# Two-layer transformer with rotary attention, top-k attention and gated feed-forward

A Trainium2 kernel in raw Bass, and a series of changes to it. Each change is traced through the code, then its result is given.

The kernel runs two layers over 1024 tokens in raw engine programs ordered by named semaphores; the second attention keeps the 128 highest-scoring keys per query. There, SP loads `qst` (two slots) and `kst` (two halves) from `rope_scratch` for 16 half-tiles `x`, and PE writes scores into a ring of four PSUM banks guarded by `ring_full` and `ring_free`. DVE copies them to `S1`, refines a threshold from ACT's sign counts, marks the keys above it, and takes eight values from each of two lists into `best`. `cut` forms `st["tau"]` from these lists, and `resolve` searches `S1` directly when the total of `flag_row` is not `RESOLVED`. Pool negates `kst[64:112]` for the lists and normalises `P1`, which PE transposes in `values`.

## The inputs

The reference program's inputs, by name, type and shape:

~~~text
L0_attn_x: float32 [2, 512, 512]
L0_attn_wq: float32 [512, 4096]
L0_attn_wk: float32 [512, 1024]
L0_attn_wv: float32 [512, 1024]
L0_attn_wo: float32 [4096, 512]
L0_ffn_w1: float32 [1792, 512]
L0_ffn_mean_w1: float32 [1792, 512]
L0_ffn_w2: float32 [512, 1792]
L0_ffn_mean_w2: float32 [512, 1792]
L0_ffn_w3: float32 [1792, 512]
L0_ffn_mean_w3: float32 [1792, 512]
L1_attn_Wq: float32 [512, 512]
L1_attn_Wk: float32 [128, 512]
L1_attn_Wv: float32 [128, 512]
L1_attn_Wo: float32 [512, 512]
L1_ffn_Wg: float32 [1376, 512]
L1_ffn_Wu: float32 [1376, 512]
L1_ffn_Wd: float32 [512, 1376]
L1_ffn_ag: float32 [1376]
L1_ffn_au: float32 [1376]
L1_ffn_ad: float32 [512]
~~~

## The kernel

This version passes the check below. Parts that the changes do not touch are left out, as marked.

~~~python
import math
from contextlib import ExitStack
import numpy as np
import concourse.bass as bass
from concourse import mybir
F32 = mybir.dt.float32
F32R = mybir.dt.float32r
ALU = mybir.AluOpType
ACT = mybir.ActivationFunctionType
AX = mybir.AxisListType
P = 128
D = 512
DC = D // P
BATCH, SEQ = 2, 512
TOK = BATCH * SEQ
TT = TOK // P
QT = SEQ // P
KVH0, G0, HD0 = 8, 4, 128
SCALE0 = float(HD0) ** -0.5
WQ0, WK0, WV0, WO0 = 0, 2048, 2560, 3072
WCOLS = 5120
KVH1, G1, HD1 = 8, 4, 16
SCALE1 = 0.25
TOPK = 128
RESOLVED = P * 16
WINDOW = 15
SIDE = (WINDOW + 1) // 2
AIM = TOPK
BIG = 2.0 ** 126
NONE = 99.0
ROUNDS = 4
PRIOR = 8.0
ACC_OF = (0, 1, 0, 2)
INT0, INT1 = 1792, 1376
NT0 = INT0 // P
NT1 = -(-INT1 // P)
FCOLS = 3 * D
MCH = 448
NEG = -3.4028234663852886e38
DROPPED = -1.6e38
TAKEN = -3.0e38
EPS = 1e-5
SPLIT_PASSES = ((0, 0), (0, 1), (1, 0))
def build_kernel(nc, x, attn0_w, ffn0_w, mean_w, attn1_w, ffn1_w, ad_rows, quant, consts, rope0, rope1, out):
    ctx = ExitStack()
    with ctx:
        def sem(name):
            return ctx.enter_context(nc.semaphore(name))
        with nc.sbuf_tensor("XT", [P, 8192], F32R) as XT:
            pass
        XT1 = ctx.enter_context(nc.sbuf_tensor("XT1", [P, 4096], F32R))
        SG = ctx.enter_context(nc.sbuf_tensor("SG", [P, 8192], mybir.dt.bfloat16))
        AF = ctx.enter_context(nc.sbuf_tensor("AF", [P, 19300], F32))
        with nc.sbuf_tensor("AR", [P, 25600], F32R) as AR:
            pass
        AR1 = ctx.enter_context(nc.sbuf_tensor("AR1", [P, 10240], F32R))
        BF = ctx.enter_context(nc.sbuf_tensor("BF", [P, 15360], F32))
        PS = ctx.enter_context(nc.psum_tensor("PS", [P, 8, 512], F32))
        scr = nc.dram_tensor("rope_scratch", (BATCH, 5, 2, P, SEQ), F32, kind="Internal").ap()
        def f32(view):
            return view.bitcast(F32)
        y = AF[:, 0:4096].rearrange("p (t d) -> p t d", t=TT)
        ident = AF[:, 4096:4224]
        sums = AF[:, 4228:4231]
        coeff = AF[:, 4232:4235]
# ... lines 66 to 104 left out
        V = AR[:, 20480:22528].rearrange("p (r s j k) -> p r s j k", r=2, s=2, j=QT)
        PT = AR[:, 22528:24576].rearrange("p (s j k) -> p s j k", s=2, j=2)
        OT = AR[:, 24576:25600].rearrange("p (s h k) -> p s h k", s=2, h=4)
# ... lines 108 to 158 left out
        def wait(eng, s, v):
            if isinstance(v, int) and v <= 0:
                return
            eng.wait_ge(s, v)
        def mm3(dst, lhs, rhs, n, flags=True, more=False, first=True):
            k = 0
            last = None
            for c in range(n):
                for a, m in SPLIT_PASSES:
                    last = nc.tensor.matmul(dst, lhs(a, c), rhs(m, c), start=(first and k == 0),
                                            stop=(k == 3 * n - 1 and not more))
                    k += 1
            return last
        def names(tag, *ns):
            return {n: sem(f"{tag}_{n}") for n in ns}
# ... lines 174 to 187 left out
        def turn_dve(dve, k, t):
            dve.wait_ge(T["high"], TT * k + t + 1)
            nc.vector.tensor_tensor(xT[:, 1, :, t * P:(t + 1) * P],
                                    PS[:, t % 2, :].rearrange("p (c k) -> p c k", c=DC),
                                    f32(xT[:, 0, :, t * P:(t + 1) * P]), ALU.subtract).then_inc(T["low"], 1)
        def norm_stats(dve, k, place, t, sem_added, n_added):
            dve.wait_ge(sem_added, n_added)
            nc.vector.bn_stats(stats[:, t, :], y[:, t, :]).then_inc(N["stats"], 1)
            dve.wait_ge(N["stats"], TT * (k - 1) + place + 1)
            nc.vector.bn_aggr(mv[:, t, :], stats[:, t, :]).then_inc(N["aggr"], 1)
        def norm_dve(dve, k, turns=True, meanwhile=lambda: None):
            a, v = TT * (k - 1), 6 * (k - 1)
            dve.wait_ge(N["aggr"], a + TT)
            nc.vector.tensor_scalar(var, mv[:, :, 1], EPS, None, ALU.add).then_inc(N["var"], 1)
            meanwhile()
            dve.wait_ge(N["sqrt"], k)
# ... lines 204 to 208 left out
            dve.wait_ge(N["var"], v + 4)
            nc.vector.tensor_scalar(nwt, nwt, -0.5, 1.5, ALU.mult, ALU.add).then_inc(N["var"], 1)
            dve.wait_ge(N["var"], v + 5)
            nc.vector.tensor_tensor(rstd, rstd, nwt, ALU.mult).then_inc(N["var"], 1)
# ... lines 213 to 220 left out
        def norm_act(act, k):
            act.wait_ge(N["var"], 6 * (k - 1) + 1)
            nc.scalar.activation(sd, var, ACT.Sqrt).then_inc(N["sqrt"], 1)
        T = names("turn", "fed", "turned", "high", "low")
        N = names("norm", "stats", "aggr", "var", "sqrt")
# ... lines 226 to 230 left out
        NU = BATCH * QT
        def head_item(h):
            return 0 if h == 0 else h + 1
# ... lines 234 to 257 left out
        def split_lo(pool, A, kind, g, h=0):
            src, dst = w_piece(kind, h, A is not A0)
            pool.wait_ge(A[f"w{kind}_hi"], (4 * g + h if kind == "q" else g) + 1)
            nc.gpsimd.tensor_tensor(dst[:, 1], src, f32(dst[:, 0]), ALU.subtract).then_inc(A[f"w{kind}_lo"], 1)
        PIECES = {0: [("q", 0, 1), ("k", 0, 1)], 1: [("o", 0, 0)], 2: [("q", 1, 1), ("v", 0, 1)],
                  3: [("q", 2, 1)], 4: [("q", 3, 1)]}
        def upcoming(g, u, last_group):
            b, j = u // QT, (u + 1) % QT
            step = 1 if j > 0 else 2
            exists = not last_group or (b == 0 and j > 0)
            return 2 * g + b + step, (b + step) % 2, g + (b + step) // 2, j, exists
        def groups(eng, body):
            body(0, True, False)
            with eng.Fori(1, KVH0 - 1) as g:
                body(g, False, False)
            body(KVH0 - 1, False, True)
        def items0(bb, j):
            its = [(5 * bb + head_item(j), "q", j)]
            if j == 0:
                its.append((5 * bb + 1, "k", 0))
            return its
        def rope_act1(act, r, src, slot):
            act.wait_ge(R0["proj"], r + 1)
            wait(act, R0["rot"], r - 1)
            nc.scalar.activation(qs[0:64, slot, :], src[64:128, :], ACT.Copy)
            nc.scalar.activation(qs[64:128, slot, :], src[0:64, :], ACT.Copy).then_inc(R0["swap"], 1)
        def slot_of(k, b, j):
            return (5 * b + (1 if k == "k" else head_item(j))) % 2
        def src0(k):
            return PS[:, 6, :] if k == "q" else PS[:, 7, :]
        def dst0(k, b, j, s):
            return qT[:, b, s, j, :] if k == "q" else kT[:, b, s, :]
# ... lines 290 to 313 left out
        def pe_vturn(pe, bb):
            pe.wait_ge(A0["vcopy"], bb + 1)
            for j in range(QT):
                last = nc.tensor.transpose(PS[:, 7, j * P:(j + 1) * P], vtmp[:, j * P:(j + 1) * P], ident)
            last.then_inc(A0["vturned"], 1)
        def pe_attn0(pe):
# ... lines 320 to 348 left out
            def turn_p(n, i):
                pe.wait_ge(A0["pnorm"], n + 1)
                for kb in range(1 if i == 0 else 0, 2):
                    for h in range(G0):
# ... lines 353 to 386 left out
            def rope_hi(r, k, b, j):
                act.wait_ge(R0["rot"], r + 1)
                nc.scalar.activation(dst0(k, b, j, 0), rot, ACT.Copy).then_inc(R0["hi"], 1)
            def vcopy(bb):
                act.wait_ge(A0["vproj"], bb + 1)
                nc.scalar.activation(vtmp, PS[:, 7, :], ACT.Copy).then_inc(A0["vcopy"], 1)
            def v_hi(bb, b):
                act.wait_ge(A0["vturned"], bb + 1)
                nc.scalar.activation(V[:, b, 0], PS[:, 7, :].rearrange("p (j k) -> p j k", j=QT), ACT.Copy)\
                    .then_inc(A0["v_hi"], 1)
            def pt_hi(n, i):
                act.wait_ge(A0["turned"], n + 1)
                k0 = 1 if i == 0 else 0
                nc.scalar.activation(PT[:, 0, k0:2, :], PS[:, 2 + k0:4, :], ACT.Copy).then_inc(A0["pt_hi"], 1)
            def o_hi(n):
                act.wait_ge(A0["pv"], n + 1)
                nc.scalar.activation(OT[:, 0], PS[:, 4, :].rearrange("p (h k) -> p h k", h=4), ACT.Copy)\
                    .then_inc(A0["o_hi"], 1)
            def mean_abs(g, s):
                act.wait_ge(A0["mean_d"], 6 * g + s + 1)
                wait(act, A0["mean_sum"], 6 * (g - 1) + s + 1 + 1)
                nc.scalar.activation(mch[:, s % 2, 0, :], mch[:, s % 2, 0, :], ACT.Abs,
                                     accum_out=part[:, s:s + 1]).then_inc(A0["mean_abs"], 1)
# ... lines 410 to 462 left out
        def pool_attn0(pool):
            def rope_sin(r, slot):
                pool.wait_ge(R0["swap"], r + 1)
                nc.gpsimd.tensor_tensor(qs[:, slot, :], qs[:, slot, :], stab, ALU.mult).then_inc(R0["sin"], 1)
            def pnorm(n, i):
                pool.wait_ge(A0["rinv"], n + 1)
                k0 = 1 if i == 0 else 0
                sl = Sm[:, i % 2, :, k0 * P:256]
                nc.gpsimd.tensor_tensor(sl, sl, rinv[:, 0:4].unsqueeze(2).to_broadcast([P, G0, (2 - k0) * P]),
                                        ALU.mult).then_inc(A0["pnorm"], 1)
            def mean(g, s):
                pool.wait_ge(A0[f"mean_in{s % 2}"], 16 * (3 * g + s // 2 + 1))
                nc.gpsimd.tensor_tensor(mch[:, s % 2, 0, :], mch[:, s % 2, 0, :], mch[:, s % 2, 1, :],
                                        ALU.subtract).then_inc(A0["mean_d"], 1)
# ... lines 477 to 513 left out
        def dve_attn0(dve):
            def rope_cos(r, k):
                dve.wait_ge(R0["swap"], r + 1)
                wait(dve, R0["rot"], r)
                nc.vector.tensor_tensor(tcos, src0(k), ctab, ALU.mult).then_inc(R0["cos"], 1)
            def rope_rot(r, slot):
# ... lines 520 to 522 left out
                wait(dve, R0["lo"], r)
                nc.vector.tensor_tensor(rot, tcos, qs[:, slot, :], ALU.add).then_inc(R0["rot"], 1)
            def rope_lo(r, k, b, j):
                dve.wait_ge(R0["hi"], r + 1)
                nc.vector.tensor_tensor(dst0(k, b, j, 1), rot, f32(dst0(k, b, j, 0)), ALU.subtract)\
                    .then_inc(R0["lo"], 1)
            def v_lo(bb, b):
                dve.wait_ge(A0["v_hi"], bb + 1)
                nc.vector.tensor_tensor(V[:, b, 1], PS[:, 7, :].rearrange("p (j k) -> p j k", j=QT),
                                        f32(V[:, b, 0]), ALU.subtract).then_inc(A0["v_lo"], 1)
            def yadd(n, t):
                dve.wait_ge(A0["yproj"], n + 1)
                nc.vector.tensor_tensor(y[:, t, :], PS[:, 5, :], y[:, t, :], ALU.add).then_inc(A0["yadd"], 1)
            def pt_lo(n, i):
                dve.wait_ge(A0["pt_hi"], n + 1)
                k0 = 1 if i == 0 else 0
                nc.vector.tensor_tensor(PT[:, 1, k0:2, :], PS[:, 2 + k0:4, :], f32(PT[:, 0, k0:2, :]),
                                        ALU.subtract).then_inc(A0["pt_lo"], 1)
            def o_lo(n):
                dve.wait_ge(A0["o_hi"], n + 1)
                nc.vector.tensor_tensor(OT[:, 1], PS[:, 4, :].rearrange("p (h k) -> p h k", h=4), f32(OT[:, 0]),
                                        ALU.subtract).then_inc(A0["o_lo"], 1)
# ... lines 545 to 555 left out
            def body(g, first, last_group):
                for u in range(NU):
# ... lines 558 to 568 left out
                    nc.vector.tensor_tensor(Sm[:, u % 2, :, k0 * P:256], src,
                                            mask0[:, k0 * P:256].unsqueeze(1).to_broadcast([P, G0, (2 - k0) * P]),
                                            ALU.add).then_inc(A0["masked"], 1)
                    if not (first and u == 0):
                        pt_lo(n - 1, (u - 1) % QT)
# ... lines 574 to 584 left out
                    dve.wait_ge(A0["exp"], n + 1)
                    wait(dve, A0["pnorm"], n)
                    nc.vector.reciprocal(rinv[:, 0:4], rsum[:, 0:4]).then_inc(A0["rinv"], 1)
                    if its:
# ... lines 589 to 610 left out
            def mean(g, s):
                wait(sp, A0["mean_abs"], 6 * g + s - 1)
                sp.dma_start(mch[:, s % 2], mean_w[slice_at(6 * g + s)].rearrange("o p w k -> p (o w) k"))\
                    .then_inc(A0[f"mean_in{s % 2}"], 16)
            def slice_at(v):
                return bass.ds(v, 1)
# ... lines 617 to 634 left out
        def ffn_sems(tag):
            return names(tag, "raw0", "raw1", "d", "sign", "w", "w13_hi", "w13_lo", "w2_hi", "w2_lo", "gate", "silu", "h",
                         "h_hi", "h_lo", "down", "yadd", "ad")
# ... lines 638 to 668 left out
            def loaded(pool, j, s):
                n = 8 * (j + 2 - s)
                pool.wait_ge(F[f"raw{s}"], n)
# ... lines 672 to 685 left out
            def w2_lo(j, s):
                pool.wait_ge(F["w2_hi"], j + 1)
                nc.gpsimd.tensor_tensor(W2[:, s, 1], raww[:, s, 0, 1024:1536], f32(W2[:, s, 0]), ALU.subtract)\
                    .then_inc(F["w2_lo"], 1)
# ... lines 690 to 706 left out
        def ffn_sign(act, F, j, s):
            act.wait_ge(F["d"], j + 1)
            nc.scalar.activation(raww[:, s, 0], raww[:, s, 0], ACT.Sign).then_inc(F["sign"], 1)
        def ffn_w13_hi(act, F, j, s):
            act.wait_ge(F["w"], j + 1)
            wait(act, F["gate"], 2 * (j - 1))
            nc.scalar.activation(W13[:, s, 0].rearrange("p m c k -> p (m c k)"), raww[:, s, 0, 0:1024],
                                 ACT.Copy).then_inc(F["w13_hi"], 1)
# ... lines 715 to 721 left out
        def act_ffn(act, F, nt, diff):
            def sign(j, s):
                if diff:
                    ffn_sign(act, F, j, s)
            def w13_hi(j, s):
                ffn_w13_hi(act, F, j, s)
            def w2_hi(j, s):
                wait(act, F["down"], TT * (j - 1))
                nc.scalar.activation(W2[:, s, 0], raww[:, s, 0, 1024:1536], ACT.Copy).then_inc(F["w2_hi"], 1)
            def silu(j, b, tile_scale):
                act.wait_ge(F["gate"], 2 * j + b + 1)
                wait(act, F["h"], 2 * (j - 1) + b + 1)
                nc.scalar.activation(sg[:, b], PS[:, 2 * b, :], ACT.Silu, scale=tile_scale).then_inc(F["silu"], 1)
            def h_hi(j, s, b):
                act.wait_ge(F["h"], 2 * j + b + 1)
                wait(act, F["down"], TT * (j - 1))
                nc.scalar.activation(hT[:, s, 0, b * SEQ:(b + 1) * SEQ], hh[:, b], ACT.Copy).then_inc(F["h_hi"], 1)
            if not diff:
                w13_hi(0, 0)
# ... lines 741 to 753 left out
        def dve_ffn(dve, F, nt, diff, k):
            def combine(j, s):
                if diff:
                    ffn_combine(dve, F, j, s)
# ... lines 758 to 766 left out
            def yadd(j, t):
                dve.wait_ge(F["down"], TT * j + t + 1)
                nc.vector.tensor_tensor(y[:, t, :], PS[:, 4 + t % 4, :], y[:, t, :], ALU.add).then_inc(F["yadd"], 1)
            def body(j, s, first, last=False):
                h(j, s, 0)
# ... lines 772 to 811 left out
        NI = 5 * BATCH
        NB = 2 * TT
        TILES1 = [0, 1, 2, 3, 5, 6, 7, 4]
        def tile_of(x):
            n = x // 2
            i = TILES1[n] % QT if x < NB else 0
            return n, i, x % 2, (i + 1) * P
        def before(x):
            return sum(1 for v in range(x) if tile_of(v)[1] > 0)
        def stat_keys(i):
            return P * min(i, 2)
        def scored(x, h):
            return 16 * x + 32 * before(x - 1) + h
        def listed(x, h, side):
            return 16 * min(x + 2, NB) + 32 * before(x) + 2 * h + side
        def keys_read(x):
            return (listed(x, 15, 1) if tile_of(x)[1] > 0 else scored(x, 15)) + 1
        def tcount(x, q, kb):
            return sum(4 * (tile_of(v)[1] + 1) for v in range(x)) + q * (tile_of(x)[1] + 1) + kb
        def sp_attn1(sp):
            assert NT0 % 2 == 0 and WO0 == 2 * FCOLS
            sp.wait_ge(F0["w2_lo"], NT0 - 1)
            sp.dma_start(raw[:, 0:WO0], attn1_w[:, 0:WO0]).then_inc(A1["raw_qkv"], 16)
            sp.wait_ge(F0["yadd"], TT * NT0)
            sp.dma_start(raw[:, WO0:WCOLS], attn1_w[:, WO0:WCOLS]).then_inc(A1["raw_wo"], 16)
            sp.dma_start(AF[:, rope1_at:rope1_at + 1024], rope1).then_inc(A1["tables"], 16)
            sp.dma_start(ztab, quant[:, 0:6]).then_inc(A1["mask"], 16)
            sp.dma_start(at_tau, quant[:, 8:24]).then_inc(A1["mask"], 16)
            sp.dma_start(at_gap, quant[:, 24:40]).then_inc(A1["mask"], 16)
            sp.dma_start(bigs, consts[:, 896:1536]).then_inc(A1["mask"], 16)
            sp.dma_start(mask0[:, 0:P], consts[:, 768:896]).then_inc(A1["mask"], 16)
            for r in range(NI):
                b, j = r // 5, r % 5
                sp.wait_ge(R1["lo"], r + 1)
                for s in range(2):
                    sp.dma_start(scr[b, j, s], f32(rq[:, r % 2, s, :])).then_inc(A1[f"stored{r % 2}"], 16)
            sp.wait_ge(A1["v"], TT)
            for s in range(2):
                sp.wait_ge(A1[f"stored{s}"], 16 * NI)
            for x in range(NB):
                n, i, hf, W = tile_of(x)
                b = n // QT
                if x >= 2:
                    sp.wait_ge(A1["ring_full"], keys_read(x - 2))
                if n % QT == 0:
                    for low in (0, 64):
                        for a, s in enumerate((0, 1, 0)):
                            src = scr[b, 4, s].rearrange("(c h) t -> c h t", c=HD1)
                            sp.dma_start(f32(kst[low + a * HD1:low + (a + 1) * HD1, 4 * hf:4 * hf + 4]),
                                         src[:, 4 * hf:4 * hf + 4]).then_inc(A1[f"kst{hf}"], 16)
                for low in (0, 64):
                    for j in range(2):
                        for a, s in enumerate((0, 0, 1)):
                            src = scr[b, 2 * hf + j, s].rearrange("(c h) t -> c h t", c=HD1)
                            sp.dma_start(f32(qst[low + a * HD1:low + (a + 1) * HD1, x % 2, 8 * j:8 * j + 8]),
                                         src[:, :, i * P:(i + 1) * P]).then_inc(A1[f"qst{x % 2}"], 16)
        def pe_attn1(pe):
            for r in range(NI):
                b, j = r // 5, r % 5
                if j < 4:
                    pe.wait_ge(A1["wq_lo"], j + 1)
                else:
                    pe.wait_ge(A1["wk_lo"], 1)
                wait(pe, R1["cos"], r - 1)
                w = W1["q"][:, :, j] if j < 4 else W1["k"]
                mm3(PS[:, 6 + r % 2, :], lambda a, c: w[:, a, c, :], lambda m, c: xT[:, m, c, b * SEQ:(b + 1) * SEQ],
                    DC).then_inc(R1["proj"], 1)
                t = r - 2
                if t < 0:
                    continue
                pe.wait_ge(A1["wv_lo"], 1)
                wait(pe, A1["v"], t - 1)
                mm3(PS[:, 4 + t % 2, 0:P], lambda a, c: xT[:, a, c, t * P:(t + 1) * P],
                    lambda m, c: W1["v"][:, m, c, :], DC).then_inc(A1["vproj"], 1)
            pe.wait_ge(A1["mask_r"], 6)
            def slot(k):
                wait(pe, A1["ring_free"], k - 3)
                return PS[:, k % 4]
            def scores(x, q):
                n, i, hf, W = tile_of(x)
                if q == 0:
                    pe.wait_ge(A1[f"kst{hf}"], 96 * (n // QT + 1))
                    pe.wait_ge(A1[f"qst{x % 2}"], 16 * 12 * (x // 2 + 1))
                for h in range(4 * q, 4 * q + 4):
                    dst = slot(scored(x, h))
                    nc.tensor.matmul(dst[:, 0:W], qst[0:48, x % 2, h, :], kst[0:48, 4 * hf + h // G1, 0:W],
                                     start=True, stop=False)
                    nc.tensor.matmul(dst[:, W - P:W], ident_r, mask_r, start=False, stop=True)\
                        .then_inc(A1["ring_full"], 1)
            def lists(x, h):
                n, i, hf, W = tile_of(x)
                q, k = qst[:, x % 2, h, :], kst[:, 4 * hf + h // G1, 0:W]
                mark = above[:, h % 3, 0:W]
                pe.wait_ge(A1["above"], 16 * before(x) + h + 1)
                dst = slot(listed(x, h, 0))
                nc.tensor.matmul(dst[:, 0:W], ident_b, causal_big[:, SEQ - W:SEQ], start=True, stop=False)
                nc.tensor.matmul(dst[:, 0:W], negbig_b, mark, start=False, stop=False)
                nc.tensor.matmul(dst[:, 0:W], q[0:48], k[0:48], start=False, stop=True).then_inc(A1["ring_full"], 1)
                if h % 8 == 0:
                    pe.wait_ge(A1["kneg"], 2 * (n // QT) + hf + 1)
                dst = slot(listed(x, h, 1))
                nc.tensor.matmul(dst[:, 0:W], big_b, mark, start=True, stop=False)
                nc.tensor.matmul(dst[:, 0:W], q[64:112], k[64:112], start=False, stop=True).then_inc(A1["ring_full"], 1)
            def values(x, q):
                n, i, hf, W = tile_of(x)
                pe.wait_ge(A1["pnorm"], 4 * x + q + 1)
                for kb in range(i + 1):
                    tn = tcount(x, q, kb)
                    wait(pe, A1["pt"], tn - 1)
                    for h in range(G1):
                        last = nc.tensor.transpose(PS[:, 4 + tn % 2, h * P:(h + 1) * P],
                                                   P1[:, q % 2, h, kb * P:(kb + 1) * P], ident)
                    last.then_inc(A1["turned"], 1)
                    if kb >= 1:
# ... lines 926 to 969 left out
        def act_attn1(act):
# ... lines 971 to 990 left out
            act.wait_ge(A1["mask"], 80)
            nc.scalar.activation(ident_r, ident, ACT.Copy).then_inc(A1["mask_r"], 1)
            nc.scalar.activation(mask_r, mask0[:, 0:P], ACT.Copy).then_inc(A1["mask_r"], 1)
            nc.scalar.activation(ident_b, ident, ACT.Copy).then_inc(A1["mask_r"], 1)
            nc.scalar.activation(causal_big, bigs[:, 0:SEQ], ACT.Copy).then_inc(A1["mask_r"], 1)
            nc.scalar.activation(big_b, bigs[:, SEQ:SEQ + P], ACT.Copy).then_inc(A1["mask_r"], 1)
            nc.scalar.activation(negbig_b, bigs[:, SEQ:SEQ + P], ACT.Copy, scale=-1.0).then_inc(A1["mask_r"], 1)
            def count(x, r):
                n, i, hf, W = tile_of(x)
                act.wait_ge(A1["thr"], ROUNDS * before(x) + r + 1)
                first = 16 * ((ROUNDS - 1) * before(x) + r)
                for h in range(16):
                    wait(act, A1["acc"], first + h - 1)
                    nc.scalar.activation(junk[h % 2][:, 0:W], S1[x % 2][:, h, 0:W], ACT.Sign,
                                         bias=st["nthr"][:, x % 2, h:h + 1],
                                         accum_out=acc[:, ACC_OF[r], h:h + 1]).then_inc(A1["acc"], 1)
            def exp(x, q):
                n, i, hf, W = tile_of(x)
                act.wait_ge(A1["nmax"], x + 1)
                un = 4 * x + q
                if un >= 2:
                    xx, qq = (x, q - 2) if q >= 2 else (x - 1, q + 2)
                    act.wait_ge(A1["turned"], tcount(xx, qq, tile_of(xx)[1]) + 1)
                for h in range(G1):
                    hd = 4 * q + h
# ... lines 1016 to 1050 left out
                    pt(xp, 2)
                    pt(xp, 3)
        def pool_attn1(pool):
            for h in range(4):
                split_lo(pool, A1, "q", 0, h)
            for k in ("k", "v", "o"):
                split_lo(pool, A1, k, 0)
            pool.wait_ge(A1["tables"], 16)
            for r in range(NI):
                pool.wait_ge(R1["swap"], r + 1)
                nc.gpsimd.tensor_tensor(qs[:, r % 2, :], qs[:, r % 2, :], stab, ALU.mult).then_inc(R1["sin"], 1)
            def norm(x, q):
                n, i, hf, W = tile_of(x)
                pool.wait_ge(A1["rinv"], 4 * x + q + 1)
                sl = P1[:, q % 2, :, 0:W]
                nc.gpsimd.tensor_tensor(sl, sl, rinv1[:, 4 * q:4 * q + 4].unsqueeze(2).to_broadcast([P, G1, W]),
                                        ALU.mult).then_inc(A1["pnorm"], 1)
            def negate(b, hf):
                k = kst[64:112, 4 * hf:4 * hf + 4]
                pool.wait_ge(A1[f"kst{hf}"], 96 * (b + 1))
                nc.gpsimd.tensor_scalar(k, f32(k), -1.0, None, ALU.mult).then_inc(A1["kneg"], 1)
                pool.wait_ge(A1["kneg"], 2 * b + hf + 1)
            negate(0, 0)
            negate(0, 1)
            for x in range(NB):
                for q in range(4):
                    norm(x, q)
                if x in (2 * QT - 2, 2 * QT - 1):
                    pool.wait_ge(A1["pnorm"], 4 * x + 4)
                    negate(1, x % 2)
        def dve_attn1(dve):
            v = nc.vector
            nc.vector.memset(Vz, 0.0).then_inc(A1["tiny"], 1)
            dve.wait_ge(A1["tables"], 16)
            def cos(r):
                dve.wait_ge(R1["swap"], r + 1)
                wait(dve, R1["rot"], r)
                v.tensor_tensor(tcos, PS[:, 6 + r % 2, :], ctab, ALU.mult).then_inc(R1["cos"], 1)
            cos(0)
            for r in range(NI):
                dve.wait_ge(R1["sin"], r + 1)
                dve.wait_ge(R1["cos"], r + 1)
                wait(dve, R1["hi"], r)
                wait(dve, R1["lo"], r)
                v.tensor_tensor(rot, tcos, qs[:, r % 2, :], ALU.add).then_inc(R1["rot"], 1)
                if r + 1 < NI:
                    cos(r + 1)
                dve.wait_ge(R1["hi"], r + 1)
                v.tensor_tensor(rq[:, r % 2, 1, :], rot, f32(rq[:, r % 2, 0, :]), ALU.subtract)\
                    .then_inc(R1["lo"], 1)
# ... lines 1101 to 1108 left out
            def step(ins):
                ins.then_inc(A1["tiny"], 1)
                tiny[0] += 1
                dve.wait_ge(A1["tiny"], tiny[0])
            def evac(x, q):
                n, i, hf, W = tile_of(x)
                if x >= 2:
                    dve.wait_ge(A1["exp"], 4 * (x - 2) + q + 1)
                    if tile_of(x - 2)[1] > 0:
                        dve.wait_ge(A1["final"], 4 * before(x - 2) + q + 1)
                for h in range(4 * q, 4 * q + 4):
                    k = scored(x, h)
                    dve.wait_ge(A1["ring_full"], k + 1)
                    v.tensor_scalar(S1[x % 2][:, h, 0:W], PS[:, k % 4, 0:W], 0.0, TAKEN, ALU.add, ALU.max,
                                    accum_out=st["rmax"][:, x % 2, h:h + 1]).then_inc(A1["ring_free"], 1)
                if i > 0:
                    for h in range(4 * q, 4 * q + 4):
                        dve.wait_ge(A1["ring_free"], scored(x, h) + 1)
                        v.bn_stats(stat6[:, h, :], S1[x % 2][:, h, 0:stat_keys(i)]).then_inc(A1["stat"], 1)
            def start(x):
                n, i, hf, W = tile_of(x)
# ... lines 1130 to 1134 left out
                N = stat_keys(i)
# ... lines 1136 to 1139 left out
                step(v.tensor_tensor(st["mdiff"], st["mdiff"], st["mdiff"], ALU.mult))
                step(v.tensor_tensor(st["vsum"], ve, vo, ALU.add))
                step(v.scalar_tensor_tensor(st["vsum"], st["mdiff"], N / 4.0, st["vsum"], ALU.mult, ALU.add))
                step(v.scalar_tensor_tensor(st["spread"], st["msum"], -0.5, st["rmax"][:, x % 2], ALU.mult, ALU.add))
                step(v.tensor_scalar(st["spread"], st["spread"], 0.36, 1e-30, ALU.mult, ALU.max))
                step(v.reciprocal(st["scaled"], st["spread"]))
                step(v.scalar_tensor_tensor(st["vsum"], st["vsum"], 1.0 / N, st["scaled"], ALU.mult, ALU.mult))
                step(v.tensor_tensor(st["spread"], st["spread"], st["vsum"], ALU.add))
                step(v.tensor_scalar(st["step"], st["spread"], ztab[:, i - 1:i], None, ALU.mult))
                step(v.tensor_scalar(st["nslope"], st["spread"], ztab[:, 2 + i:3 + i], None, ALU.mult))
                v.scalar_tensor_tensor(st["nthr"][:, x % 2], st["msum"], -0.5, st["step"], ALU.mult, ALU.add)\
                    .then_inc(A1["thr"], 1)
            def update(x, r):
                n, i, hf, W = tile_of(x)
                aim = 2.0 * AIM - W
                a, before_a, t = acc[:, ACC_OF[r]], acc[:, ACC_OF[r - 1]], st["nthr"][:, x % 2]
                dve.wait_ge(A1["acc"], 16 * ((ROUNDS - 1) * before(x) + r + 1))
                if r < 2:
                    step(v.scalar_tensor_tensor(st["step"], a, aim, st["nslope"], ALU.subtract, ALU.mult))
                else:
                    step(v.tensor_tensor(st["drop"], before_a, a, ALU.subtract))
                    step(v.tensor_tensor(st["scaled"], st["step"], st["drop"], ALU.mult))
                    step(v.scalar_tensor_tensor(st["scaled"], st["nslope"], PRIOR, st["scaled"], ALU.mult, ALU.add))
                    step(v.tensor_tensor(st["square"], st["drop"], st["drop"], ALU.mult))
                    step(v.tensor_scalar(st["square"], st["square"], PRIOR, None, ALU.add))
                    step(v.reciprocal(st["square"], st["square"]))
                    step(v.tensor_tensor(st["scaled"], st["scaled"], st["square"], ALU.mult))
                    step(v.tensor_scalar(st["err"], a, aim, None, ALU.subtract))
                    step(v.tensor_tensor(st["step"], st["scaled"], st["err"], ALU.mult))
                    step(v.tensor_tensor(st["err"], st["err"], st["err"], ALU.mult))
                    step(v.scalar_tensor_tensor(st["step"], st["err"], (WINDOW - 1.0) ** 2 + 1, st["step"],
                                                ALU.is_gt, ALU.mult))
                if r < 2:
                    v.tensor_tensor(t, t, st["step"], ALU.add).then_inc(A1["thr"], 1)
                else:
                    v.scalar_tensor_tensor(st["thr"], t, -1.0, st["step"], ALU.mult, ALU.subtract).then_inc(A1["thr"], 1)
            def mark(x, h):
                n, i, hf, W = tile_of(x)
                if h == 0:
                    dve.wait_ge(A1["thr"], ROUNDS * (before(x) + 1))
                v.tensor_scalar(above[:, h % 3, 0:W], S1[x % 2][:, h, 0:W], st["thr"][:, h:h + 1], -1.0,
                                ALU.is_ge, ALU.add, accum_out=acc[:, 2, h:h + 1]).then_inc(A1["above"], 1)
            def pick(x, h):
                W = tile_of(x)[3]
                for side in range(2):
                    k = listed(x, h, side)
                    dve.wait_ge(A1["ring_full"], k + 1)
                    v.max(best[:, h, SIDE * side:SIDE * side + SIDE], PS[:, k % 4, 0:W]).then_inc(A1["ring_free"], 1)
            def cut(x):
                n, i, hf, W = tile_of(x)
                missing, below, over = st["square"], st["err"], st["scaled"]
                rows = missing.unsqueeze(2).to_broadcast([P, 16, 16])
                dve.wait_ge(A1["above"], 16 * (before(x) + 1))
                step(v.tensor_scalar(missing, acc[:, 2], -1.0, float(TOPK - W), ALU.mult, ALU.add))
                step(v.tensor_tensor(hit, at_tau.unsqueeze(1).to_broadcast([P, 16, 16]), rows, ALU.is_equal))
                dve.wait_ge(A1["ring_free"], listed(x, 15, 1) + 1)
                step(v.tensor_tensor(val, hit, best, ALU.mult))
                step(v.tensor_reduce(below, val[:, :, 0:SIDE], AX.X, ALU.add))
                step(v.tensor_reduce(over, val[:, :, SIDE:2 * SIDE], AX.X, ALU.add))
                step(v.tensor_tensor(st["tau"][:, x % 2], below, over, ALU.subtract))
                step(v.tensor_tensor(gap[:, :, 0:WINDOW], best[:, :, 0:WINDOW], best[:, :, 1:WINDOW + 1], ALU.is_gt))
                step(v.tensor_tensor(hit, at_gap.unsqueeze(1).to_broadcast([P, 16, 16]), rows, ALU.is_equal))
                step(v.tensor_tensor(val, hit, gap, ALU.mult))
                v.tensor_reduce(flag_row, val.rearrange("p h s -> p (h s)"), AX.X, ALU.add).then_inc(A1["cut"], 1)
            def resolve(x):
                n, i, hf, W = tile_of(x)
                dve.wait_ge(A1["flag_ps"], before(x) + 1)
                step(v.tensor_copy(flag_int, PS[0:1, 7, 0:1]))
                good = dve.value_load(flag_int)
                with dve.If(good != RESOLVED):
                    dve.wait_ge(A1["exp"], 4 * x + 2)
                    for h in range(16):
                        row, wk = S1[x % 2][:, h, 0:W], work[:, 0:W]
                        v.tensor_copy(wk, row)
                        dve.drain()
                        with dve.Fori(0, TOPK // 8):
                            v.max(best[:, h, 0:8], wk)
                            dve.drain()
# ... lines 1218 to 1220 left out
                        dve.drain()
                        v.tensor_tensor(row, row, wk, ALU.add)
                        dve.drain()
                    v.memset(st["tau"][:, x % 2], -1.0e38)
                    dve.drain()
                v.tensor_copy(flag_row, flag_row).then_inc(A1["tau"], 1)
            def final(x, q):
                n, i, hf, W = tile_of(x)
                dve.wait_ge(A1["exp"], 4 * x + q + 1)
                if i > 0:
                    for h in range(4 * q, 4 * q + 4):
                        pr = P1[:, q % 2, h % 4, 0:W]
                        last = v.scalar_tensor_tensor(pr, S1[x % 2][:, h, 0:W], st["tau"][:, x % 2, h:h + 1], pr,
                                                      ALU.is_ge, ALU.mult, accum_out=rsum1[:, h:h + 1])
                    last.then_inc(A1["final"], 1)
                    dve.wait_ge(A1["final"], 4 * before(x) + q + 1)
                v.reciprocal(rinv1[:, 4 * q:4 * q + 4], rsum1[:, 4 * q:4 * q + 4]).then_inc(A1["rinv"], 1)
            for x in range(-1, NB + 2):
# ... lines 1239 to 1245 left out
                for h in range(16):
# ... lines 1247 to 1256 left out
                    if done >= 0 and h == 15:
                        dve.wait_ge(A1["yproj"], done + 1)
                        t = TILES1[done]
                        v.tensor_tensor(y[:, t, :], PS[:, 7, :], y[:, t, :], ALU.add).then_inc(A1["yadd"], 1)
                        norm_stats(dve, 3, done, t, A1["yadd"], done + 1)
                if topk:
# ... lines 1263 to 1284 left out
        CONST_DMAS = 3
        block = ctx.enter_context(nc.Block())
        @block.sync
        def _(sp):
            for t in range(TT):
                sp.dma_start(y[:, t, :], x[t * P:(t + 1) * P, :]).then_inc(s_x, 16)
            sp.dma_start(ident, consts[:, 0:128]).then_inc(s_const, 16)
            sp.dma_start(mask0, consts[:, 128:384]).then_inc(s_const, 16)
            sp.dma_start(AF[:, base + WCOLS:base + WCOLS + 1024], rope0).then_inc(s_const, 16)
# ... lines 1294 to 1357 left out
                dve.wait_ge(T["fed"], t + 1)
            for t in range(TT):
                turn_dve(dve, 0, t)
            dve_attn0(dve)
            def first_weights():
                dve.wait_ge(A0["coeff"], 1)
                ffn_combine(dve, F0, 0, 0)
            norm_dve(dve, 1, meanwhile=first_weights)
            dve_ffn(dve, F0, NT0, True, 2)
            norm_dve(dve, 2)
            dve_attn1(dve)
            norm_dve(dve, 3)
            dve.wait_ge(F1["ad"], 16)
            dve_ffn(dve, F1, NT1, False, 4)
            norm_dve(dve, 4, turns=False)
def _constants():
    i = np.arange(P)
    ident = np.eye(P, dtype=np.float32)
    neg = np.float32(NEG)
    prev = np.where(i[None, :] > i[:, None], np.float32(0), neg)
    diag = np.where(i[None, :] <= i[:, None], np.float32(0), neg)
    causal = np.concatenate([np.zeros((P, 384), np.float32), diag], axis=1)
    consts = np.concatenate([ident, prev, diag, np.zeros((P, 384), np.float32),
                             np.maximum(diag, np.float32(DROPPED)),
                             np.where(causal < 0, -2 * BIG, -BIG), BIG * ident], axis=1).astype(np.float32)
    def table(inv_freq, freq_of_row):
        ang = np.arange(SEQ, dtype=np.float32)[None, :] * inv_freq[freq_of_row][:, None]
        sign = np.where(np.arange(P) < 64, np.float32(-1), np.float32(1))[:, None]
        return np.concatenate([np.cos(ang), np.sin(ang) * sign], axis=1).astype(np.float32)
    half0 = HD0 // 2
    f0 = (np.float32(10000.0) ** (-np.arange(half0, dtype=np.float32) / np.float32(half0))).astype(np.float32)
    f1 = (np.float32(1.0) / np.float32(10000.0) ** (np.arange(0, HD1, 2, dtype=np.float32) / np.float32(HD1)))
    rope0 = table(f0, np.arange(P) % half0)
    rope1 = table(f1.astype(np.float32), (np.arange(P) % 64) // 8)
    return consts, rope0, rope1
def _normal_quantile(p):
    lo, hi = -8.0, 8.0
    for _ in range(60):
        mid = 0.5 * (lo + hi)
        lo, hi = (mid, hi) if 0.5 * (1.0 + math.erf(mid / math.sqrt(2.0))) < p else (lo, mid)
    return 0.5 * (lo + hi)
def _quantiles():
    q = np.arange(P)[:, None] + P * np.arange(1, QT)[None, :] + 1.0
    z = np.vectorize(_normal_quantile)(1.0 - AIM / q)
    slope = 0.25 * np.sqrt(2 * np.pi) * np.exp(z * z / 2) / q
    j = np.arange(SIDE)
    at_tau = np.concatenate([np.where(j < SIDE - 1, j + 1, NONE), -j])
    at_gap = np.concatenate([np.where(j < SIDE - 1, j + 1, NONE), np.where(j < SIDE - 1, -1 - j, 0)])
    where = np.broadcast_to(np.concatenate([at_tau, at_gap]), (P, 4 * SIDE))
    return np.concatenate([-0.5 * z, -slope, np.zeros((P, 2)), where], axis=1).astype(np.float32)
def _chunks(w):
    n = w.shape[1] // P
    return w.reshape(DC, P, n, P).transpose(2, 1, 0, 3)
def _layout(i):
    wq, wk, wv = (_chunks(np.asarray(i[k])) for k in ("L0_attn_wq", "L0_attn_wk", "L0_attn_wv"))
    wo = np.asarray(i["L0_attn_wo"]).reshape(KVH0, G0, P, D).transpose(0, 2, 1, 3).reshape(KVH0, P, G0 * D)
    wq = wq.reshape(KVH0, G0, P, DC * P).transpose(0, 2, 1, 3).reshape(KVH0, P, G0 * DC * P)
    attn0 = np.concatenate([wq, wk.reshape(KVH0, P, -1), wv.reshape(KVH0, P, -1), wo], axis=2)
    def ffn(w1, w3, w2, nt):
        pad = nt * P - w1.shape[0]
        w1, w3 = (np.pad(w, ((0, pad), (0, 0))) for w in (w1, w3))
        w2 = np.pad(w2, ((0, 0), (0, pad)))
        g, u = (_chunks(w.T).reshape(nt, P, D) for w in (w1, w3))
        return np.concatenate([g, u, w2.T.reshape(nt, P, D)], axis=2)
    a = lambda n: np.asarray(i[n])
    ffn0 = np.stack([ffn(a("L0_ffn_w1"), a("L0_ffn_w3"), a("L0_ffn_w2"), NT0),
# ... lines 1424 to 1428 left out
    def heads_last(w, n):
        return w.reshape(n // 8, 8, HD1, D).transpose(0, 2, 1, 3).reshape(n // 8 * P, D)
# ... lines 1431 to 1442 left out
def kernel(**inputs):
# ... lines 1444 to 1447 left out
    for name, a in _layout(inputs).items():
        a = np.ascontiguousarray(a)
        arrays[f"in_{name}"] = a
        args.append(nc.dram_tensor(f"in_{name}", a.shape, mybir.dt.from_np(a.dtype), kind="ExternalInput").ap())
    args.append(nc.dram_tensor("out_0", (TOK, D), F32, kind="ExternalOutput").ap())
# ... lines 1453 to 1456 left out
~~~

## The check

Each version is built for the chip and then run in the instruction-level simulator with its race detector on. The run must end, and the outputs must be finite and agree with the reference within bounds. A version can fail by a data race (a PSUM bank conflict among them), a semaphore race, a deadlock, NaN or inf, wrong values, a read of memory that it has not written, or a refusal by the build. The simulator fills memory that was never written with NaN and refuses most reads of bytes that still belong to an earlier tile.

## Change 1, to the kernel above

~~~diff
--- before.py
+++ after.py
@@ -1190,7 +1190,7 @@
                 missing, below, over = st["square"], st["err"], st["scaled"]
                 rows = missing.unsqueeze(2).to_broadcast([P, 16, 16])
                 dve.wait_ge(A1["above"], 16 * (before(x) + 1))
-                step(v.tensor_scalar(missing, acc[:, 2], -1.0, float(TOPK - W), ALU.mult, ALU.add))
+                step(v.tensor_scalar(missing, acc[:, 2], -1.0, float(TOPK), ALU.mult, ALU.add))
                 step(v.tensor_tensor(hit, at_tau.unsqueeze(1).to_broadcast([P, 16, 16]), rows, ALU.is_equal))
                 dve.wait_ge(A1["ring_free"], listed(x, 15, 1) + 1)
                 step(v.tensor_tensor(val, hit, best, ALU.mult))
@@ -1376,10 +1376,9 @@
     neg = np.float32(NEG)
     prev = np.where(i[None, :] > i[:, None], np.float32(0), neg)
     diag = np.where(i[None, :] <= i[:, None], np.float32(0), neg)
-    causal = np.concatenate([np.zeros((P, 384), np.float32), diag], axis=1)
     consts = np.concatenate([ident, prev, diag, np.zeros((P, 384), np.float32),
                              np.maximum(diag, np.float32(DROPPED)),
-                             np.where(causal < 0, -2 * BIG, -BIG), BIG * ident], axis=1).astype(np.float32)
+                             np.full((P, SEQ), -BIG), BIG * ident], axis=1).astype(np.float32)
     def table(inv_freq, freq_of_row):
         ang = np.arange(SEQ, dtype=np.float32)[None, :] * inv_freq[freq_of_row][:, None]
         sign = np.where(np.arange(P) < 64, np.float32(-1), np.float32(1))[:, None]
~~~

The change drops `W` from the constant that `cut` adds when forming `missing`, and fills the `causal_big` constants with a uniform `-BIG`. Two things are to be checked: whether `missing`, formed from `acc[:, 2]`, either selects the right `st["tau"]` or sends the tile to `resolve`, and whether no causally masked key that `pick` lists in `best` can set a `st["tau"]` that `final` uses.

`mark` compares S1 with `thr` for W keys and accumulates into `acc[:, 2]` with `ALU.add`; c counts the keys at or above the threshold. `missing` becomes 128 - `acc[:, 2]`. The entries of `at_tau` and `at_gap` run from -7 to 7, with `NONE` = 99 as filler. A total of `RESOLVED` = 2048 needs a 1 from each of the 16 heads on all 128 partitions, so `with dve.If(good != RESOLVED):` is likely taken for every tile that runs `cut`.

A masked key has S1 at -1.6e38, below the threshold. On side 0 of `lists` it receives the same -BIG as an unmasked key, and it can enter `best`. Those values are finite.

`resolve` then refills `best` by 16 trips of `v.max` on copies of `S1`. Tiles with `i > 0` have at least 129 unmasked keys per row, so 128 picks reach no masked one. Its `If` block ends with `v.memset(st["tau"][:, x % 2], -1.0e38)` and a drain, which replaces the listed value.

Verdict: it passes the check.

Result: the version passed the check.

## Change 2, to the kernel above

~~~diff
--- before.py
+++ after.py
@@ -1177,7 +1177,7 @@
                 n, i, hf, W = tile_of(x)
                 if h == 0:
                     dve.wait_ge(A1["thr"], ROUNDS * (before(x) + 1))
-                v.tensor_scalar(above[:, h % 3, 0:W], S1[x % 2][:, h, 0:W], st["thr"][:, h:h + 1], -1.0,
+                v.tensor_scalar(above[:, h % 3, 0:W], S1[x % 2][:, h, 0:W], st["thr"][:, h:h + 1], 0.0,
                                 ALU.is_ge, ALU.add, accum_out=acc[:, 2, h:h + 1]).then_inc(A1["above"], 1)
             def pick(x, h):
                 W = tile_of(x)[3]
~~~

The change gives `mark` 0.0 instead of -1.0 as the second scalar of the `ALU.is_ge`, `ALU.add` instruction that fills `above` and `acc[:, 2]`. Two things are to be checked: whether `lists` separates the keys on either side of the threshold wherever the values in `best` are used, and whether `missing` and `flag_row` in `cut` send every tile with a wrong `st["tau"]` to `resolve`.

`mark` writes 1 for a key at or above the threshold and 0 for one below. On side 0 of `lists` an unmasked key gets -BIG - BIG + score above and -BIG + score below; with BIG = 2^126 the score is lost either way. On side 1 the keys above get BIG minus the score. The lists therefore do not hold the scores nearest the threshold. The largest magnitude is 2^127, inside fp32, so `best` stays finite. `cut` uses its values only in products with `hit`, directly or through `gap`.

`acc[:, 2]` is the plain count c, so `missing` = -c + 128 - W. Tiles that reach `cut` have W of 256, 384 or 512, so `missing` is at most -128. `at_tau` and `at_gap` hold -7 to 7 and 99, hence every `hit` is 0, `val` is 0 and `flag_row` is 0 on all partitions.

`good` then differs from `RESOLVED` = 2048 and `resolve` runs on every such tile. It copies rows of `S1`, refills `best` with `v.max(best[:, h, 0:8], wk)` and sets `st["tau"]` to -1.0e38, so neither `above` nor the old lists reach `final`.

Verdict: it passes the check.

Result: the version passed the check.

## Change 3, to the kernel above

~~~diff
--- before.py
+++ after.py
@@ -851,9 +851,11 @@
             for x in range(NB):
                 n, i, hf, W = tile_of(x)
                 b = n // QT
-                if x >= 2:
-                    sp.wait_ge(A1["ring_full"], keys_read(x - 2))
+                if x >= 3:
+                    sp.wait_ge(A1["ring_full"], keys_read(x - 3))
                 if n % QT == 0:
+                    if x >= 2:
+                        sp.wait_ge(A1["ring_full"], keys_read(x - 2))
                     for low in (0, 64):
                         for a, s in enumerate((0, 1, 0)):
                             src = scr[b, 4, s].rearrange("(c h) t -> c h t", c=HD1)
~~~

The change makes `sp_attn1` wait for `keys_read(x - 3)` before each tile's loads, keeping `keys_read(x - 2)` only where `kst` is reloaded. Two things are to be checked: whether the DMAs into `qst[:, x % 2]` start only after every matmul of tile `x - 2` has read that slot, and whether the DMAs into `kst` start only after the last reads of the half they overwrite.

`sp_attn1` loads tile `x` into `qst` slot `x % 2`, which tile x - 2 used. At x = 2, n is 1, so `if x >= 3:` and `if n % QT == 0:` are both false, and no wait stands between tile 1's loads and tile 2's. PE meanwhile reads `qst[0:48, x % 2, h, :]` of tile 0 for 16 heads, finished only when `ring_full` reaches `keys_read(0)` = 16. SP's last waits before the loop concern `A1["v"]` and `stored0`/`stored1`, and no earlier one concerns `scores`. Tile 2's DMAs can overwrite slot 0 under those matmuls. Later, `keys_read(x - 3)` does not count the last matmuls of tile x - 2.

`kst` is reloaded at x = 8 and 9, behind `keys_read(6)` and `keys_read(7)`, the last first-batch tiles of halves 0 and 1. The Trainium skill (TensorE: Matmul & The Clock Gate) has matmuls complete in program order, so this place holds.

A second fault follows: tile 2's increments of `qst0` can fill the 192 that tile 0 waits for. Each reports a write already made into slot 0, so the unordered overwrite is met first.

Verdict: it fails with a data race.

Result: the version failed with a data race.

~~~text
RaceCondition: Single-core race (core 0)
WRITE(XT1) without proper synchronization with prior op READ(XT1) which is PE instruction #4858, but this WRITE is only synchronized with PE instructions through #4857. The current op is SDMA packets on HWDGE queue of SP (qSPDynamicHW) engines 0,1,2,3,4,5,6,7,8,9,10,11,12,13,14,15 (#153 on engine 0).
Prior Instruction I-3203 :  PE Matmult wait:S[a1_qst0]>=192 out=[dt.float32@PS_set:[[4096, 128], [1, 128]]] in=[dt.float32r@AR1_set:[[10240, 48], [1, 128]], dt.float32r@XT1_set:[[4096, 48], [1, 128]]] start_tensor_calc=True stop_tensor_calc=False tile_size=(64, 128) tile_position=(0, 0) 
[cut]
~~~

## Change 4, to the kernel above

~~~diff
--- before.py
+++ after.py
@@ -1076,7 +1076,6 @@
                 for q in range(4):
                     norm(x, q)
                 if x in (2 * QT - 2, 2 * QT - 1):
-                    pool.wait_ge(A1["pnorm"], 4 * x + 4)
                     negate(1, x % 2)
         def dve_attn1(dve):
             v = nc.vector
~~~

The change removes the wait on `A1["pnorm"]` that `pool_attn1` makes before `negate(1, x % 2)`. Two things are to be checked: whether `negate` touches no bytes that the preceding `norm` instructions may still be reading or writing, and whether the wait on `kst{hf}` inside `negate` by itself orders it after the second batch's keys have landed and the old keys have been read.

`norm(x, 3)` reads and writes `P1[:, 1, :, 0:W]` and reads `rinv1`; the following `negate(1, x % 2)` reads and writes `kst[64:112, ...]`. The two name different buffers, so no byte is shared. They do share partitions 64 to 111.

Inside `negate`, `kst{hf}` must reach 96 * 2 = 192. SP issues 2 * 3 loads of 16 per half and batch, so 192 means the second batch has landed, and SP issues it only after `keys_read(x - 2)`. The keys are ordered by this wait alone. It says nothing of `norm`: at x = 6 the reload of half 0 depends on `keys_read(6)`, which counts score and list matmuls.

What is left is Pool against Pool. Core k serves the partitions 16k to 16k + 15 of an instruction, counted from its first: `norm` spans 128 partitions, so cores 4 to 6 serve 64 to 111; `negate` starts at 64 with 48 partitions, so cores 0 to 2 serve them. By the Trainium skill (GPSIMD Engine Reference) consecutive Pool instructions are no barrier between cores. Core 0 can finish its share of `norm(6, 3)` and read partitions 64 to 79 for `negate(1, 0)` while core 4 still works there, unordered. Two cores both reading, or both writing, the same 16 partitions at once are a hazard even where no byte is shared.

Verdict: it fails with a data race.

Result: the version failed with a data race.

~~~text
RaceCondition: Serialization hazard (Pool instruction with Q7 core 4 reading SBUF partitions 64-79 then Pool instruction with Q7 core 0 reading SBUF partitions 64-79): the earlier instruction is Pool instruction #420 and engine Pool is only synchronized with Pool instructions through #418 when the current instruction issues; two Q7 cores both reading, or both writing, the same 16 SBUF partitions at the same time can corrupt data and hang the Pool engine (seen on trn2 hardware). Make the Pool engine wait for the earlier instruction's completion before it issues the current one.
Earlier instruction:
[cut]
~~~

## Change 5, to the kernel above

~~~diff
--- before.py
+++ after.py
@@ -1069,7 +1069,6 @@
                 k = kst[64:112, 4 * hf:4 * hf + 4]
                 pool.wait_ge(A1[f"kst{hf}"], 96 * (b + 1))
                 nc.gpsimd.tensor_scalar(k, f32(k), -1.0, None, ALU.mult).then_inc(A1["kneg"], 1)
-                pool.wait_ge(A1["kneg"], 2 * b + hf + 1)
             negate(0, 0)
             negate(0, 1)
             for x in range(NB):
~~~

The change removes the wait on `A1["kneg"]` with which `negate` in `pool_attn1` ends, so the Pool queue goes on to its next instruction directly. Two things are to be checked: whether a `kneg` count of `2 * (n // QT) + hf + 1` assures `lists` that its half of `kst` is negated, and whether every later access to `kst[64:112]` is ordered after the `negate` that writes it.

`negate` runs in the order (0, 0), (0, 1), (1, 0), (1, 1), each adding 1 to `kneg`, and `lists` waits for `2 * (n // QT) + hf + 1`, that is 1, 2, 3 and 4. An instruction completes only when all eight cores are done, and each core takes its instructions in order, so the counts arrive in that order and assure the half.

`lists` reads `k[64:112]` behind that wait, while `scores` reads only `kst[0:48]`. SP reloads `kst` behind `keys_read(x - 2)`, which counts those list matmuls. The accesses to `kst` are ordered.

The Pool queue itself is not. After `negate(0, 1)` comes `norm(0, 0)`, which waits for `rinv` of 1. Tile 0 has `i` = 0, so its `final` needs no lists and nothing in that chain waits for `kneg`. Core k serves the partitions 16k to 16k + 15 of an instruction, counted from its first: `negate` starts at partition 64 with 48 partitions, so cores 0 to 2 serve it; in the 128-partition `norm`, cores 4 to 6 serve 64 to 111. The Trainium skill (GPSIMD Engine Reference) gives no barrier between them, so core 4 can enter partitions 64 to 79 while core 0 is still there, which is a hazard even though the buffers differ. `negate(1, 0)` before `norm(7, 0)` has lost its wait too.

Verdict: it fails with a data race.

Result: the version failed with a data race.

~~~text
RaceCondition: Serialization hazard (Pool instruction with Q7 core 0 reading SBUF partitions 64-79 then Pool instruction with Q7 core 4 reading SBUF partitions 64-79): the earlier instruction is Pool instruction #392 and engine Pool is only synchronized with Pool instructions through #389 when the current instruction issues; two Q7 cores both reading, or both writing, the same 16 SBUF partitions at the same time can corrupt data and hang the Pool engine (seen on trn2 hardware). Make the Pool engine wait for the earlier instruction's completion before it issues the current one.
Earlier instruction:
[cut]
~~~
